# Re-timing of the weight splits, block sums and effective-weight fold across the steps of a row, on the Pool, Activation and Vector engines

A Trainium2 kernel in raw Bass, reviewed for correctness before it was run.

## The reference

~~~python
import numpy as np
import jax
import jax.numpy as jnp
def _softmax(x, axis=-1):
    return jax.nn.softmax(x, axis=axis)
def _gelu(x):
    return jax.nn.gelu(x, approximate=True)
def _silu(x):
    return jax.nn.silu(x)
def _sigmoid(x):
    return jax.nn.sigmoid(x)
def _layernorm(x, axis=-1, eps=1e-05):
    m = jnp.mean(x, axis=axis, keepdims=True)
    v = jnp.var(x, axis=axis, keepdims=True)
    return (x - m) / jnp.sqrt(v + eps)
def _scatter_add(tgt, idx, src, axis=0):
    return tgt.at[idx].add(src)
def _segment_sum(src, seg, n):
    return jax.ops.segment_sum(src, seg, n)
kernel_name = 'mk_cond_resid_d2_seqx_r4_eee6aa'
def setup_inputs(seed: int=0):
    np.random.seed(seed)
    _w = jnp.asarray
    def _rec_inputs():
        import jax
        import jax.numpy as jnp
        _rk = jax.random.key(seed)
        x = 7.22e-05 + 1 * jax.random.normal(jax.random.fold_in(_rk, 1), (8, 512, 256), jnp.float32)
        _lenS = 512 - jax.random.randint(jax.random.fold_in(_rk, 7), (8,), 0, max(1, 512 // 4) + 1, jnp.int32)
        _lenS2 = 512 - jax.random.randint(jax.random.fold_in(_rk, 8), (8,), 0, max(1, 512 // 4) + 1, jnp.int32)
        cond_8 = -0.104238 + 1.01173 * jax.random.normal(jax.random.fold_in(_rk, 11), (8, 8), jnp.float32)
        return (x, cond_8)
    x, cond_8 = _rec_inputs()
    def _L0_cond_setup():
        import jax, jax.numpy as jnp
        import numpy as np
        TOP_K = 2
        NUM_MOE_LAYERS = 12
        def _gemma_mlp(x, gate_w, up_w, down_w):
            g = jnp.einsum('bsh,hi->bsi', x, gate_w)
            u = jnp.einsum('bsh,hi->bsi', x, up_w)
            return jnp.einsum('bsi,ih->bsh', jax.nn.gelu(g, approximate=True) * u, down_w)
        key = jax.random.key(seed)
        ks = jax.random.split(key, 8)
        B, S, H, I, E = (32, 64, 256, 1024, 8)
        std = 0.02
        return {'x': jax.random.normal(ks[0], (B, S, H), jnp.float32), 'router_logits': jax.random.normal(ks[1], (B, E), jnp.float32), 'skill_gate': jax.random.normal(ks[2], (E, H, I), jnp.float32) * std, 'skill_up': jax.random.normal(ks[3], (E, H, I), jnp.float32) * std, 'skill_down': jax.random.normal(ks[4], (E, I, H), jnp.float32) * std, 'shared_gate': jax.random.normal(ks[5], (H, I), jnp.float32) * std, 'shared_up': jax.random.normal(ks[6], (H, I), jnp.float32) * std, 'shared_down': jax.random.normal(ks[7], (I, H), jnp.float32) * std}
    _L0_cond_all = _L0_cond_setup()
    _L0_cond_in = {k: v for k, v in _L0_cond_all.items() if k in ('skill_gate', 'skill_up', 'skill_down', 'shared_gate', 'shared_up', 'shared_down')}
    del _L0_cond_all
    def _L1_cond_setup():
        import jax, jax.numpy as jnp
        import numpy as np
        R = 16
        ALPHA = 32.0
        SCALING = ALPHA / R
        key = jax.random.key(seed)
        ks = jax.random.split(key, 6)
        B, T, C, O, E = (16, 375, 256, 256, 8)
        x = jax.random.normal(ks[0], (B, T, C), dtype=jnp.float32)
        w = jax.random.uniform(ks[1], (B, E), dtype=jnp.float32)
        W_base = jax.random.normal(ks[2], (O, C), dtype=jnp.float32) * 0.02
        b_base = jax.random.normal(ks[3], (O,), dtype=jnp.float32) * 0.02
        As = jax.random.normal(ks[4], (E, R, C), dtype=jnp.float32) * 0.02
        Bs = jax.random.normal(ks[5], (E, O, R), dtype=jnp.float32) * 0.02
        return {'x': x, 'w': w, 'W_base': W_base, 'b_base': b_base, 'As': As, 'Bs': Bs}
    _L1_cond_all = _L1_cond_setup()
    _L1_cond_in = {k: v for k, v in _L1_cond_all.items() if k in ('W_base', 'b_base', 'As', 'Bs')}
    del _L1_cond_all
    return {'x': x, 'cond_8': cond_8, 'L0_cond_skill_gate': _L0_cond_in['skill_gate'], 'L0_cond_skill_up': _L0_cond_in['skill_up'], 'L0_cond_skill_down': _L0_cond_in['skill_down'], 'L0_cond_shared_gate': _L0_cond_in['shared_gate'], 'L0_cond_shared_up': _L0_cond_in['shared_up'], 'L0_cond_shared_down': _L0_cond_in['shared_down'], 'L1_cond_W_base': _L1_cond_in['W_base'], 'L1_cond_b_base': _L1_cond_in['b_base'], 'L1_cond_As': _L1_cond_in['As'], 'L1_cond_Bs': _L1_cond_in['Bs']}
def reference(x, cond_8, L0_cond_skill_gate, L0_cond_skill_up, L0_cond_skill_down, L0_cond_shared_gate, L0_cond_shared_up, L0_cond_shared_down, L1_cond_W_base, L1_cond_b_base, L1_cond_As, L1_cond_Bs):
    import jax
    import jax.numpy as jnp
    def _L0_cond_ref(x, router_logits, skill_gate, skill_up, skill_down, shared_gate, shared_up, shared_down):
        import jax, jax.numpy as jnp
        import numpy as np
        TOP_K = 2
        NUM_MOE_LAYERS = 12
        def _gemma_mlp(x, gate_w, up_w, down_w):
            g = jnp.einsum('bsh,hi->bsi', x, gate_w)
            u = jnp.einsum('bsh,hi->bsi', x, up_w)
            return jnp.einsum('bsi,ih->bsh', jax.nn.gelu(g, approximate=True) * u, down_w)
        B = x.shape[0]
        E = skill_gate.shape[0]
        rw = jax.nn.softmax(router_logits.astype(jnp.float32), axis=-1)
        w, sel = jax.lax.top_k(rw, TOP_K)
        w = w / w.sum(axis=-1, keepdims=True)
        w = w.astype(x.dtype)
        scale = 1.0 / NUM_MOE_LAYERS
        w = scale * w + (1.0 - scale) * jax.lax.stop_gradient(w)
        dense_w = jnp.zeros((B, E), x.dtype).at[jnp.arange(B)[:, None], sel].add(w)
        def step(acc, params):
            g, u, d, we = params
            return (acc + we[:, None, None] * _gemma_mlp(x, g, u, d), None)
        out, _ = jax.lax.scan(step, jnp.zeros_like(x), (skill_gate, skill_up, skill_down, dense_w.T))
        out = out + _gemma_mlp(x, shared_gate, shared_up, shared_down)
        return out
    def _L1_cond_ref(x, w, W_base, b_base, As, Bs):
        import jax, jax.numpy as jnp
        import numpy as np
        R = 16
        ALPHA = 32.0
        SCALING = ALPHA / R
        out = jnp.einsum('btc,oc->bto', x, W_base) + b_base
        h = jnp.einsum('btc,erc->bter', x, As)
        lora = jnp.einsum('bter,eor,be->bto', h, Bs, w)
        return out + lora * SCALING
    x = x + _L0_cond_ref(x, cond_8, L0_cond_skill_gate, L0_cond_skill_up, L0_cond_skill_down, L0_cond_shared_gate, L0_cond_shared_up, L0_cond_shared_down)
    x = x + _L1_cond_ref(x, cond_8, L1_cond_W_base, L1_cond_b_base, L1_cond_As, L1_cond_Bs)
    return x
_drawn_inputs = setup_inputs
def setup_inputs(seed=0):
    import zlib
    import numpy as np
    out = dict(_drawn_inputs(seed))
    spreads = {}
    factors = {'L1_cond_b_base': 3.275}
    for name, (base, spread) in spreads.items():
        noise = np.random.default_rng([zlib.crc32(name.encode()), seed]).standard_normal(out[name].shape)
        drawn = base * np.exp(spread * noise) if base else spread * noise
        out[name] = jnp.asarray(drawn.astype(out[name].dtype))
    for name, factor in factors.items():
        out[name] = (out[name] * factor).astype(out[name].dtype)
    return out
~~~

## The kernel before

This version passed the check below.

Parts that the change does not touch are left out, as marked.

~~~python
from contextlib import ExitStack
import concourse.bass as bass
from concourse import mybir
ALU = mybir.AluOpType
ACT = mybir.ActivationFunctionType
AX_X = mybir.AxisListType.X
F32 = mybir.dt.float32
F32R = mybir.dt.float32r
U32 = mybir.dt.uint32
P = 128
TOP_K = 2
MOE_SCALE = 1.0 / 12
LORA_SCALE = 32.0 / 16
GATE, UP = 0, 1
S2, S3, S4, S1, A11, A22, A12 = range(7)
B11, B21, B22, T1, T2, T3, T4 = range(7)
A21, B12 = S1, T1
BLOCKS_A = [[A11, A12], [A21, A22]]
BLOCKS_B = [[B11, B12], [B21, B22]]
PRODUCTS = [(0, A11, B11, True), (2, S1, T1, True), (3, S3, T3, True), (1, S2, T2, True),
            (0, A12, B21, False), (2, S4, B22, False), (3, A22, T4, False)]
NP = len(PRODUCTS)
BANKS = [0, 2, 3, 1]
def cond_resid_kernel(nc, x, cond, skill_gate, skill_up, skill_down, shared_gate, shared_up,
                      shared_down, w_base, b_base, lora_a, lora_b, out):
    B, S, H = x.shape
    E, _, I = skill_gate.shape
    R = lora_a.shape[1]
    HC = H // P
    IC = I // P
    PAIRS = IC // 2
    PW = 2 * P
    TT = S // P
    K = TOP_K * IC
    Q = B // 2
    NU = Q * PAIRS
    assert HC == 2 and TT == 4 and E * R == P and H == 256 and S == 512 and E == 8
    assert PAIRS == 4 and Q == 4
    L1_STEP = 6
    CONST_STEP = 3
    BW_STEP = 5
    COEF_STEP = 13
    FOLD_STEP = 12
    W_EFF_STEP = 13
    W_EFF_LO_STEP = 14
    X_STEP = 12
    X_FIRST_STEP = 6
    X1_LO_STEP = 4
    TURN_STEP = 7
    SEVEN = [1, 2, 4, 5, 7]
    FIRST_SEVEN = SEVEN[2:]
    WHOLE_FIRST = len(SEVEN) - len(FIRST_SEVEN)
    NS = len(SEVEN)
    HS = S // 2
    with ExitStack() as ctx:
        def sb(name, shape, dt=F32):
            return ctx.enter_context(nc.sbuf_tensor(name, shape, dt))
        def psum(name):
            return ctx.enter_context(nc.psum_tensor(name, [P, 512], F32))
        def sem(name):
            return ctx.enter_context(nc.semaphore(name))
        wide = sb("wide", [P, PAIRS, 2 * 2 * NP * P], F32R)
        sh_dn = sb("sh_dn", [P, 2 * PAIRS * 2 * H], F32R)
        xc = [sb(f"xc{n}", [P, 2 * NP * S], F32R) for n in range(2)]
        inner_s = [sb(f"inner_{n}", [P, 4, S], F32R) for n in ("hi", "lo")]
        raw01 = sb("raw01", [P, 2, 6 * PW])
        xbuf = sb("xbuf", [P, 12 * PW])
        post = sb("post", [P, 11 * S])
        stage = sb("stage", [P, 2, HC * S])
        b_t = sb("b_t", [P, H])
        w_id = sb("w_id", [P, HC * H])
        w_eff = sb("w_eff", [P, HC * H])
        bias = sb("bias", [P, H])
        bias_t = sb("bias_t", [P, HC])
        ident = sb("ident", [P, P])
        logits = sb("logits", [P, B, E])
        top = sb("top", [P, B, 8])
        top_e = sb("top_e", [P, B, 8], U32)
        shifted = sb("shifted", [P, B, 8])
        expd = sb("expd", [P, B, 8])
        total = sb("total", [P, B])
        rtotal = sb("rtotal", [P, B])
        prob = sb("prob", [P, B, TOP_K])
        psumk = sb("psumk", [P, B])
        rpsumk = sb("rpsumk", [P, B])
        wk = sb("wk", [P, B, TOP_K])
        wk_rest = sb("wk_rest", [P, B, TOP_K])
        lora_w = sb("lora_w", [P, B])
        coef = sb("coef", [P, B, 3])
        coef_now = sb("coef_now", [P, 2, 3])
        table = sb("table", [P, 1])
        ring = [psum(f"ps_ring{i}") for i in range(4)]
        acc = [[psum(f"ps_acc{b}{m}") for m in range(HC)] for b in range(2)]
        ps_acc = acc[0]
        ps_misc = acc[1]
        last_bank = [acc[1][0], acc[1][1], ring[0], ring[1]]
        xt_dram = nc.dram_tensor("xt_scratch", [B, P, HC * S], F32, kind="Internal").ap()
        sh_dram = nc.dram_tensor("sh_scratch", [B, P, HC * S], F32, kind="Internal").ap()
        rights_dram = nc.dram_tensor("rights_scratch", [B - 1, P, 2 * NP * HS], F32, kind="Internal").ap()
        LO = 2 * NP * P
# ... lines 101 to 143 left out
        EX = 6 * PW
        GROUP = 3 * PW
# ... lines 146 to 273 left out
        b_t_done = sem("b_t_done")
        bw_ready = sem("bw_ready")
        w_eff_done = sem("w_eff_done")
        w_eff_ready = sem("w_eff_ready")
        o_ready = sem("o_ready")
        o_t_done = sem("o_t_done")
        ex_product = sem("ex_product")
        ex_copied = sem("ex_copied")
        ex_v_done = sem("ex_v_done")
        ex_u1_done = sem("ex_u1_done")
        ex_c_done = sem("ex_c_done")
        ex_c22_done = sem("ex_c22_done")
        ex_gelu = sem("ex_gelu")
        ex_mul = sem("ex_mul")
        ex_s1_made = sem("ex_s1_made")
        ex_s_made = sem("ex_s_made")
        ex_s_hi = sem("ex_s_hi")
        ex_s_split = sem("ex_s_split")
        gu_hi = sem("gu_hi")
        ex_t1_made = sem("ex_t1_made")
        ex_t_made = sem("ex_t_made")
        ex_t_hi = sem("ex_t_hi")
        ex_t_ready = sem("ex_t_ready")
        ident_zero = sem("ident_zero")
        ident_ready = sem("ident_ready")
        s1_made = sem("s1_made")
        s_made = sem("s_made")
        t_made = sem("t_made")
        v_done = sem("v_done")
        c22_done = sem("c22_done")
        base_ready = sem("base_ready")
        x_rows = x.rearrange("b (p t) h -> b p t h", t=TT)
        out_rows = out.rearrange("b (p t) h -> b p t h", t=TT)
        sk_gate = skill_gate.rearrange("e (c p) i -> e p c i", p=P)
        sk_up = skill_up.rearrange("e (c p) i -> e p c i", p=P)
        sk_down = skill_down.rearrange("e (j c p) h -> e j p c h", p=P, c=2)
        FIRST = [0, 2, 1, 3]
        FIRST_DONE = [[0, 4, 1, 5], [2, 6, 3, 7]]
        def nth(u, t):
            return 4 * u + (FIRST[t] if u == 0 else t) + 1
        def blocks(u, part, t):
            return (FIRST_DONE[part][t] if u == 0 else 8 * u + 4 * part + t) + 1
        def matrix_no(u, part):
            return 2 * (u - PAIRS) + part
        def products(u, part, n):
            return 8 * PAIRS + NP * matrix_no(u, part) + n + 1
        def rights(q, n):
            return 4 if q == 0 else 4 + NP * (q - 1) + n
        LEFT_BLOCKS = [3, 4, 6, 8]
        LEFT_SUMS = [5, 7, 9, 10]
        LAST_PARTS = [(c, slice(h * S // 2, (h + 1) * S // 2)) for c in range(2) for h in range(2)]
        SPLIT_FIRST = {0: 2, 2: 3, 5: 4, 7: 5, 8: 6, 12: 7, 13: 8, 14: 9}
        SPLIT_LATER = {1: 2, 6: 4, 7: 5, 8: 6, 12: 7, 13: 8, 14: 9}
        SUMS_FIRST = {4: 2, 7: 3, 12: 4, 14: 5}
        SUMS_LATER = {1: 1, 6: 2, 12: 4, 14: 5}
        def sevens_of(first):
            return FIRST_SEVEN if first else SEVEN
        def seventh(b, k, first):
            return sum(2 * pr < k for pr in sevens_of(first)) + (0 if first else b * NS - WHOLE_FIRST)
        def whole(b, k, first):
            now = k - 2 * sum(2 * pr < k for pr in sevens_of(first))
            return now if first else b * (K - 2 * NS) + 2 * WHOLE_FIRST + now
        def seven_no(b, n_s):
            return b * NS + n_s - WHOLE_FIRST
        block = ctx.enter_context(nc.Block())
        @block.sync
        def _(sp):
            sg = shared_gate.rearrange("(c p) i -> p c i", p=P)
            su = shared_up.rearrange("(c p) i -> p c i", p=P)
            sd = shared_down.rearrange("(j c p) h -> j p c h", p=P, c=2)
            def load_gate_up(j):
                cols = slice(j * PW, (j + 1) * PW)
                sp.dma_start(raw_part(j % 2, GATE), sg[:, :, cols]).then_inc(sh_landed[j], 16)
                sp.dma_start(raw_part(j % 2, UP), su[:, :, cols]).then_inc(sh_landed[j], 16)
            def load_down(j):
                sp.dma_start(raw_dn(j % 2).rearrange("p (c h) -> p c h", c=2), sd[j]).then_inc(dn_landed[j], 16)
            def load_routed(b, s, pairs):
                e = sp.value_load(top_e[0:1, b, s:s + 1], min_val=0, max_val=E - 1)
                gate = sk_gate[bass.ds(e, 1)].rearrange("e p c i -> (e p) c i")
                up = sk_up[bass.ds(e, 1)].rearrange("e p c i -> (e p) c i")
                down = sk_down[bass.ds(e, 1)].rearrange("e j p c h -> (e j) p c h")
                for j in pairs:
                    if s > 0:
                        sp.wait_ge(weights_ready, b * (TOP_K * PAIRS) + j + 1)
                    else:
                        sp.wait_ge(weights_ready, b * (TOP_K * PAIRS) - PAIRS + j + 1)
                    fill_slot(j, gate, up, down)
            def fill_slot(j, gate, up, down):
                cols = slice(j * PW, (j + 1) * PW)
                sp.dma_start(routed_part(j, GATE), gate[:, :, cols]).then_inc(raw_landed[j], 16)
                sp.dma_start(routed_part(j, UP), up[:, :, cols]).then_inc(raw_landed[j], 16)
                sp.dma_start(dn_of(raw[j]), down[j]).then_inc(raw_landed[j], 16)
            def load_x_blocks(b, blk):
                rows = x[b].rearrange("(a r t) h -> r t a h", r=32, t=TT)
                for c in range(HC):
                    for g in range(4):
                        h0 = c * P + 32 * g
                        sp.dma_start(blk[32 * g:32 * (g + 1), c, :].rearrange("r (t a h) -> r t a h", t=TT, h=32),
                                     rows[:, :, :, h0:h0 + 32]).then_inc(x_landed[b % 2], 16)
            def store_xt(qn, r):
                if qn == 0:
                    sp.wait_ge(xt0_in, 2 * r + 2)
                else:
                    sp.wait_ge(xt_in, 4 * (qn - 1) + 2 * r + 2)
                sp.dma_start(xt_dram[2 * qn + r], xbuf[:, r * 2 * S:(r + 1) * 2 * S]).then_inc(xt_stored[r], 16)
            def shared_place(q, n):
# ... lines 380 to 550 left out
        def _(pool):
            G = nc.gpsimd
# ... lines 553 to 590 left out
            for u in range(NU):
# ... lines 592 to 618 left out
                if u < PAIRS - 1:
                    pool.wait_ge(sh_landed[u + 1], 32)
                    pool.wait_ge(left_hi, LEFT_SUMS[u])
                    pool.wait_ge(left_ready, LEFT_SUMS[u])
                    left_sums(u + 1)
            def sums_of_weights(b, n_s, b_first=False):
                s_, j = divmod(SEVEN[n_s], PAIRS)
                st = seven_no(b, n_s)
                pool.wait_ge(raw_landed[j], b * (48 * TOP_K) + 48 * (s_ + 1))
                if not (b_first and SEVEN[n_s] == FIRST_SEVEN[0]):
                    pool.wait_ge(ex_s_split, st)
                v = gu_of(raw[j]).rearrange("p g (c i) -> p g c i", c=HC)
                a11, a12 = v[:, :, 0, P:PW], v[:, :, 1, P:PW]
                a21, a22 = v[:, :, 0, 0:P], v[:, :, 1, 0:P]
                s1, s2, s3, s4 = (s_tmp[:, :, n, :] for n in (S1, S2, S3, S4))
                G.tensor_tensor(s1, a21, a22, ALU.add).then_inc(ex_s1_made, 1)
                G.tensor_tensor(s3, a11, a21, ALU.subtract)
                pool.wait_ge(ex_s1_made, 2 * st + 1)
                G.tensor_tensor(s2, s1, a11, ALU.subtract).then_inc(ex_s1_made, 1)
                pool.wait_ge(ex_s1_made, 2 * st + 2)
                G.tensor_tensor(s4, a12, s2, ALU.subtract).then_inc(ex_s_made, 1)
            def ex_c22(b, n_s):
                st = seven_no(b, n_s)
                pool.wait_ge(ex_v_done, st + 1)
                pool.wait_ge(ex_u1_done, st + 1)
                for part in (GATE, UP):
                    half = slice(part * HS, (part + 1) * HS)
                    last = G.tensor_tensor(ex_v[:, half], ex_v[:, half], ex_u1[:, half], ALU.add)
                last.then_inc(ex_c22_done, 1)
            def row_sum(b):
                pool.wait_ge(xf_landed, b * 16 + 16)
                pool.wait_ge(base_landed, b * 16 + 16)
                for n in range(4):
                    part = slice(n * HS, (n + 1) * HS)
                    done = G.tensor_tensor(base[:, part], base[:, part], xf[:, part], ALU.add)
                done.then_inc(base_ready, 1)
            def row(b, first, last):
                if first:
                    row_sum(b)
                    pool.wait_ge(sh_stored, 16 * B)
                    sums_of_weights(b, 2, True)
                else:
                    ex_c22(b, 0)
                    ex_c22(b, 1)
                    sums_of_weights(b, 2)
                sums_of_weights(b, 3)
                if not first:
                    row_sum(b)
                ex_c22(b, 2)
                ex_c22(b, 3)
                sums_of_weights(b, 4)
                if not last:
                    sums_of_weights(b + 1, 0)
                ex_c22(b, 4)
                if not last:
                    sums_of_weights(b + 1, 1)
            row(0, True, False)
            with pool.Fori(1, B - 1) as i:
                row(i, False, False)
            row(B - 1, False, True)
        @block.tensor
        def _(pe):
            PASSES = [(0, 0), (0, 1), (1, 0)]
            def product(dst, left_, right_, start, stop, adds=False):
                for n, (a, b) in enumerate(PASSES):
                    last = pe.matmul(dst, left_[a], right_[b], start=start and n == 0,
                                     stop=stop and n == len(PASSES) - 1, skip_group_check=adds)
                return last
            def output(j, part, t, bank):
                for c in range(HC):
                    last = product(ring[bank][:], [left(j, hl, part, BLOCKS_A[t // 2][c]) for hl in range(2)],
                                   [right(0, hl, BLOCKS_B[c][t % 2]) for hl in range(2)], c == 0, c == HC - 1)
                last.then_inc(product_done, 1)
            def first_gate(r):
                for c in range(HC):
                    if r == 0:
                        pe.wait_ge(left_hi, c + 1)
                    pe.wait_ge(right_hi, 2 * r + c + 1)
                    for i, bank in ((0, 0), (1, 2)):
                        if r > 0 and c == 0:
                            pe.wait_ge(sh_gelu, i + 1)
                        pe.matmul(ring[bank][:], left(0, 0, GATE, BLOCKS_A[i][c]), right(0, 0, BLOCKS_B[c][r]),
                                  start=c == 0, stop=False)
                    if r == 0:
                        pe.wait_ge(left_ready, c + 1)
                    for i, bank in ((0, 0), (1, 2)):
                        pe.matmul(ring[bank][:], left(0, 1, GATE, BLOCKS_A[i][c]), right(0, 0, BLOCKS_B[c][r]),
                                  start=False, stop=False)
                    pe.wait_ge(right_ready, 2 * r + c + 1)
                    for i, bank in ((0, 0), (1, 2)):
                        last = pe.matmul(ring[bank][:], left(0, 0, GATE, BLOCKS_A[i][c]),
                                         right(0, 1, BLOCKS_B[c][r]), start=False, stop=c == HC - 1)
                        if c == HC - 1:
                            last.then_inc(product_done, 1)
            def first_unit():
                first_gate(0)
                pe.wait_ge(left_ready, LEFT_BLOCKS[0])
                output(0, UP, 0, 3)
                pe.wait_ge(x_landed[1], 16)
                for c in range(HC):
                    turn(acc[1][c], x_nat1, c)
                output(0, UP, 2, 1)
                first_gate(1)
                pe.wait_ge(sh_mul, 1)
                output(0, UP, 1, 3)
                pe.wait_ge(sh_mul, 2)
                output(0, UP, 3, 1)
# ... lines 726 to 979 left out
        def _(act):
# ... lines 981 to 1190 left out
                st = seven_no(b, n_s)
                act.wait_ge(ex_product, st * NP + 5)
                act.wait_ge(mul_done, whole(b, k, first))
                gelu_of(gelu[0][:, 0:HS], ring[0][:, 0:HS]).then_inc(ex_gelu, 1)
                act.wait_ge(ex_c_done, 2 * st + 1)
                gelu_of(gelu[0][:, HS:S], ex_c12[:, 0:HS]).then_inc(ex_gelu, 1)
                act.wait_ge(ex_c_done, 2 * st + 2)
                act.wait_ge(ex_c22_done, st + 1)
                gelu_of(gelu[1].rearrange("p (t n) -> p t n", t=2), ex_c2[:, :, 0:HS]).then_inc(ex_gelu, 1)
            def ex_inner_hi(b, k, n_s):
                st = seven_no(b, n_s)
                for i in range(2):
                    act.wait_ge(ex_mul, 3 * st + 2 + i)
                    act.wait_ge(down_done, b * K + k + i - 3)
                    take_hi(inner_s[0][:, k % 4 + i, :], inner[i]).then_inc(inner_hi, 1)
            def row(b, par, first, last):
                split_at = SPLIT_FIRST if first else SPLIT_LATER
                sums_at = SUMS_FIRST if first else SUMS_LATER
                def split_pair(pr):
                    seven = pr % (2 * PAIRS) in sevens_of(first and pr < 2 * PAIRS)
                    if pr >= 2 * PAIRS:
                        if not last:
                            split_routed(b + 1, 0, pr - 2 * PAIRS, seven, down_done, b * K + 2 * pr - 6)
                    elif pr >= PAIRS:
                        split_routed(b, 1, pr - PAIRS, seven, down_done, b * K + 2 * pr - 6)
                    elif first:
                        split_routed(b, 0, pr, seven, product_done, products(NU - PAIRS + pr, UP, NP - 1))
                    else:
                        split_routed(b, 0, pr, seven, down_done, b * K + 2 * pr - 6)
                def split_sums(n_s):
                    if n_s < NS:
                        split_sums_w(b, par, n_s, first)
                    elif not last:
                        split_sums_w(b + 1, 1 - par, n_s - NS, False)
                def fold_hi():
                    act.wait_ge(w_eff_done, b + 1)
                    take_hi(w_eff_s[0], w_eff[:]).then_inc(w_eff_hi, 1)
                for k in range(K):
                    if k // 2 in sevens_of(first):
                        if k % 2 == 0:
                            n_s = SEVEN.index(k // 2)
                            if k // 2 - 1 in sevens_of(first):
                                ex_inner_hi(b, k - 2, n_s - 1)
                            ex_copy_out(b, k, n_s, first)
                            if k == 2:
                                act.wait_ge(down_done, b * K)
                                split_routed_dn(3)
                                layer1_hi(b - 1)
                            if k in sums_at:
                                split_sums(sums_at[k])
                            if k in split_at:
                                split_pair(split_at[k])
                            if k == W_EFF_LO_STEP:
                                fold_hi()
                            ex_copy_u1(n_s, b)
                            ex_gelu_of(b, k, n_s, first)
                            if k // 2 + 1 not in sevens_of(first):
                                ex_inner_hi(b, k, n_s)
                        continue
                    act.wait_ge(gate_done, whole(b, k, first) + 1)
                    if k < 2 and first:
                        act.wait_ge(sh_mul, 4 * (NU - 1) + k + 1)
                    elif k // 2 - 1 in sevens_of(first) or k < 2:
                        act.wait_ge(ex_mul, 3 * seventh(b, k, first))
                    else:
                        act.wait_ge(mul_done, whole(b, k - 1, first))
                    gelu_of(gelu[k % 2], ring[k % 2][:]).then_inc(gelu_done, 1)
                    if k == L1_STEP + 1 and not first:
                        add_bias(b - 1)
                        split_sums(3)
                    if k in sums_at:
                        split_sums(sums_at[k])
                    if k in split_at:
                        split_pair(split_at[k])
                    if k == 0 and not first:
                        split_routed_gu(b, 0, 3, ex_product, (b * NS - WHOLE_FIRST) * NP).then_inc(gu_hi, 1)
                    if k == (BW_STEP if first else 0):
                        act.wait_ge(b_t_done, 1)
                        act.wait_ge(coef_ready, b + 1)
                        if not first:
                            act.wait_ge(fold_done, b)
                        nc.scalar.activation(bw_s[0], b_t[:], ACT.Identity, scale=coef_now[:, par, TOP_K:TOP_K + 1])\
                            .then_inc(bw_hi, 1)
                    act.wait_ge(mul_done, whole(b, k, first) + 1)
                    if k >= 4 or not first:
                        act.wait_ge(down_done, b * K + k - 3)
                    else:
                        act.wait_ge(sh_down_done, 2 * NU - 1 + k // 2)
                    take_hi(inner_s[0][:, k % 4, :], inner[k % 2]).then_inc(inner_hi, 1)
                    if first and k == 1:
                        acc0_to_stage(Q - 1)
                    if first and k == CONST_STEP:
                        act.wait_ge(layer1_landed, 6 * 16)
                        act.wait_ge(product_done, products(NU - 1, UP, NP - 1))
                        act.wait_ge(rights_stored, 32 * (Q - 1))
                        take_hi(a_s[0], a_nat).then_inc(a_hi, 1)
                    if k == (X_FIRST_STEP if first else X_STEP) and not last:
                        act.wait_ge(xf_landed, b * 16 + 32)
                        if first:
                            act.wait_ge(sums_stored, 16)
                            take_hi(x_cur(1, 0), xf).then_inc(x_hi, 1)
                        else:
                            act.wait_ge(ex_product, (b * NS - WHOLE_FIRST) * NP)
                            take_hi(x_cur(1 - par, 0)[:, HS:S], xf[:, HS:S]).then_inc(x_hi, 1)
            row(0, 0, True, False)
            with act.Fori(0, (B - 2) // 2) as i:
                row(i * 2 + 1, 1, False, False)
                row(i * 2 + 2, 0, False, False)
            row(B - 1, 1, False, True)
            for n, (c, cols) in enumerate(LAST_PARTS):
                act.wait_ge(x1_done, (B - 1) * 2 + n + 1)
                take_hi(x1_s[0][:, c, cols], x1[:, c * S:(c + 1) * S][:, cols]).then_inc(x1_hi, 1)
        @block.vector
        def _(dve):
            V = nc.vector
            def take_lo(dst, src, hi):
                return V.tensor_tensor(dst, src, hi.bitcast(F32), ALU.subtract)
            def split_left(j):
                dve.wait_ge(left_hi, LEFT_BLOCKS[j])
                take_lo(lefts(j, 1, slice(0, 2), S1, A12 + 1), raw4(j), lefts(j, 0, slice(0, 2), S1, A12 + 1))\
                    .then_inc(left_ready, 1)
            def split_sums(j):
                dve.wait_ge(left_hi, LEFT_SUMS[j])
                take_lo(lefts(j, 1, slice(0, 2), S2, S1 + 1), s_tmp, lefts(j, 0, slice(0, 2), S2, S1 + 1))\
                    .then_inc(left_ready, 1)
            def split_shared_down(j):
# ... lines 1317 to 1565 left out
                    inner_rest(b, k - 2)
                dve.wait_ge(ex_gelu, 3 * st + 1)
                dve.wait_ge(inner_ready, b * K + k)
                ex_inner(par, s, inner[0][:, 0:HS], gelu[0][:, 0:HS], ring[0][:, HS:S])
                dve.wait_ge(ex_product, st * NP + 6)
                dve.wait_ge(ex_u1_done, st + 1)
                V.tensor_tensor(ex_c12, ring[2][:], ex_u1, ALU.add).then_inc(ex_c_done, 1)
                dve.wait_ge(ex_product, st * NP + 7)
                V.tensor_tensor(ex_c21, ring[3][:], ex_u1, ALU.add).then_inc(ex_c_done, 1)
                dve.wait_ge(ex_gelu, 3 * st + 2)
                dve.wait_ge(ex_c_done, 2 * st + 1)
                ex_inner(par, s, inner[0][:, HS:S], gelu[0][:, HS:S], ex_c12[:, HS:S])
                dve.wait_ge(ex_gelu, 3 * st + 3)
                dve.wait_ge(ex_c_done, 2 * st + 2)
                dve.wait_ge(ex_mul, 3 * st + 2)
                ex_inner(par, s, inner[1].rearrange("p (t n) -> p t n", t=2),
                         gelu[1].rearrange("p (t n) -> p t n", t=2), ex_c2[:, :, HS:S])
            def row(b, par, first, last):
                split_at = SPLIT_FIRST if first else SPLIT_LATER
                sums_at = SUMS_FIRST if first else SUMS_LATER
                def split_pair(pr):
                    if pr < 2 * PAIRS:
                        split_routed(b, pr // PAIRS, pr % PAIRS, pr in sevens_of(first))
                    elif not last:
                        split_routed(b + 1, 0, pr - 2 * PAIRS, pr - 2 * PAIRS in SEVEN)
                def split_sums(n_s):
                    if n_s < NS:
                        split_sums_w(b, par, n_s)
                    elif not last:
                        split_sums_w(b + 1, 1 - par, n_s - NS)
                def fold_sum():
                    dve.wait_ge(fold_done, b + 1)
                    dve.wait_ge(w_id_done, HC)
                    V.tensor_tensor(w_eff[:], ps_misc[0][:], w_id[:], ALU.add).then_inc(w_eff_done, 1)
                def rest_of_x():
                    dve.wait_ge(x_hi, b + 2)
                    cols = slice(0, 2 * S) if first else slice(HS, S)
                    take_lo(x_cur(1 - par, 1)[:, cols], xf[:, cols], x_cur(1 - par, 0)[:, cols]).then_inc(x_ready, 1)
                for k in range(K):
                    s = k // IC
                    if k // 2 in sevens_of(first):
                        if k % 2 == 0:
                            ex_seven(b, par, k, SEVEN.index(k // 2), k // 2 - 1 in sevens_of(first), last and k + 2 == K)
                            if k == 2:
                                dve.wait_ge(weights_hi, b * (TOP_K * PAIRS) + 4)
                                take_lo(dn_of(ex_all(1, 3)), dn_of(raw[3]), dn_of(ex_all(0, 3))).then_inc(weights_ready, 1)
                            if k == X1_LO_STEP and not first:
                                fold_lo(b - 1)
                            elif k in sums_at:
                                split_sums(sums_at[k])
                            elif k in split_at and not (last and k + 2 == K):
                                split_pair(split_at[k])
                            if last and k + 2 == K:
                                inner_rest_of(b, k, 0)
                                inner_rest_of(b, k, 1)
                                fold_lo(b)
                            elif k // 2 + 1 not in sevens_of(first):
                                inner_rest(b, k)
                            if k == X1_LO_STEP and not first:
                                layer1_lo(b - 1)
                            elif k in sums_at and k in split_at:
                                split_pair(split_at[k])
                        continue
                    dve.wait_ge(gelu_done, whole(b, k, first) + 1)
                    dve.wait_ge(up_done, whole(b, k, first) + 1)
                    if k % 2 == 0 and not (k == 0 and first):
                        dve.wait_ge(inner_ready, b * K + k)
                    if k == 0:
                        if first:
                            dve.wait_ge(coef_done, 2)
                            V.tensor_copy(coef_now[:, 0, :], coef[:, 0, :]).then_inc(coef_ready, 1)
                        dve.wait_ge(coef_ready, b + 1)
                    if first and k < 2:
                        dve.wait_ge(sh_inner_hi, 4 * (NU - 1) + k + 1)
                    V.scalar_tensor_tensor(out=inner[k % 2], in0=gelu[k % 2], scalar=coef_now[:, par, s:s + 1],
                                           in1=ring[2 + k % 2][:], op0=ALU.mult, op1=ALU.mult)\
                        .then_inc(mul_done, 1)
                    if k == L1_STEP + 1 and not first:
                        turn_output(b - 1)
                        split_sums(3)
                    if k == 0 and not first:
                        dve.wait_ge(gu_hi, b)
                        take_lo(gu_of(ex_all(1, 3)), gu_of(raw[3]), gu_of(ex_all(0, 3)))
                    if k == 1 and not first:
                        layer1_sum(b - 1)
                    if k in sums_at:
                        split_sums(sums_at[k])
                    if k in split_at:
                        split_pair(split_at[k])
                    if k == (BW_STEP if first else 0):
                        dve.wait_ge(bw_hi, b + 1)
                        V.scalar_tensor_tensor(out=bw_s[1], in0=b_t[:], scalar=coef_now[:, par, TOP_K:TOP_K + 1],
                                               in1=bw_s[0].bitcast(F32), op0=ALU.mult, op1=ALU.subtract)\
                            .then_inc(bw_ready, 1)
                    if k % 2 == 1 and (k // 2 + 1 not in sevens_of(first) or (last and k + 3 == K)):
                        inner_rest(b, k - 1)
                    if first and k == 1:
                        acc1_to_stage(Q - 1)
                    if k == CONST_STEP and first:
                        layer1_constants()
                    if k == (X_FIRST_STEP if first else X_STEP) and not last:
                        rest_of_x()
                    if k == W_EFF_STEP:
                        fold_sum()
                    if k == COEF_STEP and not last:
                        V.tensor_copy(coef_now[:, 1 - par, :], coef[:, b + 1, :]).then_inc(coef_ready, 1)
            def last_lo(n):
                c, cols = LAST_PARTS[n]
                dve.wait_ge(x1_hi, (B - 1) * 2 + n + 1)
                take_lo(x1_s[1][:, c, cols], x1[:, c * S:(c + 1) * S][:, cols], x1_s[0][:, c, cols])\
                    .then_inc(x1_ready, 1)
            row(0, 0, True, False)
            with dve.Fori(0, (B - 2) // 2) as i:
                row(i * 2 + 1, 1, False, False)
                row(i * 2 + 2, 0, False, False)
            row(B - 1, 1, False, True)
            dve.wait_ge(base_ready, B)
            for c in range(HC):
                if c == 0:
                    dve.wait_ge(sum_done, B)
                else:
                    dve.wait_ge(down_done, B * K)
                for half in range(2):
                    cols = LAST_PARTS[2 * c + half][1]
                    V.tensor_tensor(x1[:, c * S:(c + 1) * S][:, cols], ps_acc[c][:, cols],
                                    base[:, c * S:(c + 1) * S][:, cols], ALU.add).then_inc(x1_done, 1)
                if c == 0:
                    last_lo(0)
                    last_lo(1)
            last_lo(2)
            last_lo(3)
            dve.wait_ge(out_landed, (B - 1) * 128)
            for t in range(TT):
                dve.wait_ge(l1_done, (B - 1) * 2 + t + 1)
                V.tensor_tensor(o_row[:, t, :], last_bank[t][:, 0:H], bias[:], ALU.add).then_inc(o_ready, 1)
_INS = ["x", "cond_8", "L0_cond_skill_gate", "L0_cond_skill_up", "L0_cond_skill_down", "L0_cond_shared_gate",
        "L0_cond_shared_up", "L0_cond_shared_down", "L1_cond_W_base", "L1_cond_b_base", "L1_cond_As",
        "L1_cond_Bs"]
def kernel(**inputs):
    import numpy as _np
    import concourse.bacc as _bacc
    from concourse import mybir as _mybir
    from concourse.bass_utils import run_bass_kernel_spmd as _run
    nc = _bacc.Bacc("TRN2", target_bir_lowering=False, num_devices=1)
    arrays, args = {}, []
    for name in _INS:
        a = _np.ascontiguousarray(inputs[name])
        arrays[f"in_{name}_dram"] = a
        args.append(nc.dram_tensor(f"in_{name}_dram", a.shape, _mybir.dt.from_np(a.dtype), kind="ExternalInput").ap())
    shape = inputs["x"].shape
    args.append(nc.dram_tensor("out_0_dram", shape, _mybir.dt.float32, kind="ExternalOutput").ap())
    cond_resid_kernel(nc, *args)
    r = _run(nc, [arrays], core_ids=[0])
    return r.results[0]["out_0_dram"]
~~~

## The change

The change evens out the work around the boundary between two rows of the routed loop. The block sums for the next row's first two seven-product pairs are made and split earlier. The splits of the next row's pairs 0 and 1 are gathered at step 14. Pair 3's gate/up split moves to step 1, and the fold of the effective layer-1 weight moves on the Vector engine from step 13 to step 14. The split tables may now hold a tuple of pairs, which `pairs_of` unpacks, and the arithmetic is meant to stay the same.

~~~diff
--- before.py
+++ after.py
@@ -40,9 +40,8 @@
     CONST_STEP = 3
     BW_STEP = 5
     COEF_STEP = 13
     FOLD_STEP = 12
-    W_EFF_STEP = 13
     W_EFF_LO_STEP = 14
     X_STEP = 12
     X_FIRST_STEP = 6
     X1_LO_STEP = 4
@@ -321,12 +320,14 @@
             return 4 if q == 0 else 4 + NP * (q - 1) + n
         LEFT_BLOCKS = [3, 4, 6, 8]
         LEFT_SUMS = [5, 7, 9, 10]
         LAST_PARTS = [(c, slice(h * S // 2, (h + 1) * S // 2)) for c in range(2) for h in range(2)]
-        SPLIT_FIRST = {0: 2, 2: 3, 5: 4, 7: 5, 8: 6, 12: 7, 13: 8, 14: 9}
-        SPLIT_LATER = {1: 2, 6: 4, 7: 5, 8: 6, 12: 7, 13: 8, 14: 9}
-        SUMS_FIRST = {4: 2, 7: 3, 12: 4, 14: 5}
-        SUMS_LATER = {1: 1, 6: 2, 12: 4, 14: 5}
+        SPLIT_FIRST = {0: 2, 2: 3, 5: 4, 7: 5, 8: 6, 12: 7, 14: (8, 9)}
+        SPLIT_LATER = {0: 2, 6: 4, 7: 5, 8: 6, 12: 7, 14: (8, 9)}
+        SUMS_FIRST = {4: 2, 7: 3, 12: 4, 13: 5}
+        SUMS_LATER = {0: 1, 6: 2, 12: 4, 13: 5}
+        def pairs_of(split):
+            return split if isinstance(split, tuple) else (split,)
         def sevens_of(first):
             return FIRST_SEVEN if first else SEVEN
         def seventh(b, k, first):
             return sum(2 * pr < k for pr in sevens_of(first)) + (0 if first else b * NS - WHOLE_FIRST)
@@ -668,11 +669,10 @@
                 ex_c22(b, 3)
                 sums_of_weights(b, 4)
                 if not last:
                     sums_of_weights(b + 1, 0)
+                    sums_of_weights(b + 1, 1)
                 ex_c22(b, 4)
-                if not last:
-                    sums_of_weights(b + 1, 1)
             row(0, True, False)
             with pool.Fori(1, B - 1) as i:
                 row(i, False, False)
             row(B - 1, False, True)
@@ -1238,9 +1238,10 @@
                                 layer1_hi(b - 1)
                             if k in sums_at:
                                 split_sums(sums_at[k])
                             if k in split_at:
-                                split_pair(split_at[k])
+                                for pr in pairs_of(split_at[k]):
+                                    split_pair(pr)
                             if k == W_EFF_LO_STEP:
                                 fold_hi()
                             ex_copy_u1(n_s, b)
                             ex_gelu_of(b, k, n_s, first)
@@ -1260,10 +1261,11 @@
                         split_sums(3)
                     if k in sums_at:
                         split_sums(sums_at[k])
                     if k in split_at:
-                        split_pair(split_at[k])
-                    if k == 0 and not first:
+                        for pr in pairs_of(split_at[k]):
+                            split_pair(pr)
+                    if k == 1 and not first:
                         split_routed_gu(b, 0, 3, ex_product, (b * NS - WHOLE_FIRST) * NP).then_inc(gu_hi, 1)
                     if k == (BW_STEP if first else 0):
                         act.wait_ge(b_t_done, 1)
                         act.wait_ge(coef_ready, b + 1)
@@ -1613,9 +1615,12 @@
                                 fold_lo(b - 1)
                             elif k in sums_at:
                                 split_sums(sums_at[k])
                             elif k in split_at and not (last and k + 2 == K):
-                                split_pair(split_at[k])
+                                for pr in pairs_of(split_at[k]):
+                                    split_pair(pr)
+                            if k == W_EFF_LO_STEP:
+                                fold_sum()
                             if last and k + 2 == K:
                                 inner_rest_of(b, k, 0)
                                 inner_rest_of(b, k, 1)
                                 fold_lo(b)
@@ -1623,9 +1628,10 @@
                                 inner_rest(b, k)
                             if k == X1_LO_STEP and not first:
                                 layer1_lo(b - 1)
                             elif k in sums_at and k in split_at:
-                                split_pair(split_at[k])
+                                for pr in pairs_of(split_at[k]):
+                                    split_pair(pr)
                         continue
                     dve.wait_ge(gelu_done, whole(b, k, first) + 1)
                     dve.wait_ge(up_done, whole(b, k, first) + 1)
                     if k % 2 == 0 and not (k == 0 and first):
@@ -1642,17 +1648,17 @@
                         .then_inc(mul_done, 1)
                     if k == L1_STEP + 1 and not first:
                         turn_output(b - 1)
                         split_sums(3)
-                    if k == 0 and not first:
+                    if k == 1 and not first:
                         dve.wait_ge(gu_hi, b)
                         take_lo(gu_of(ex_all(1, 3)), gu_of(raw[3]), gu_of(ex_all(0, 3)))
-                    if k == 1 and not first:
                         layer1_sum(b - 1)
                     if k in sums_at:
                         split_sums(sums_at[k])
                     if k in split_at:
-                        split_pair(split_at[k])
+                        for pr in pairs_of(split_at[k]):
+                            split_pair(pr)
                     if k == (BW_STEP if first else 0):
                         dve.wait_ge(bw_hi, b + 1)
                         V.scalar_tensor_tensor(out=bw_s[1], in0=b_t[:], scalar=coef_now[:, par, TOP_K:TOP_K + 1],
                                                in1=bw_s[0].bitcast(F32), op0=ALU.mult, op1=ALU.subtract)\
@@ -1664,10 +1670,8 @@
                     if k == CONST_STEP and first:
                         layer1_constants()
                     if k == (X_FIRST_STEP if first else X_STEP) and not last:
                         rest_of_x()
-                    if k == W_EFF_STEP:
-                        fold_sum()
                     if k == COEF_STEP and not last:
                         V.tensor_copy(coef_now[:, 1 - par, :], coef[:, b + 1, :]).then_inc(coef_ready, 1)
             def last_lo(n):
                 c, cols = LAST_PARTS[n]
~~~

## The check

The check is the build for the chip, then a run in the instruction-level simulator with its race detector on. The run must end, and the outputs must be finite and agree with the reference within bounds. The ways it can end:

A. it passes
B. a data race: two accesses to the same memory (SBUF, PSUM or DRAM) that nothing orders, a PSUM bank conflict among them
C. a semaphore race: a wait that different increments can meet, or an increment or clear that is not ordered with a wait and can change what the wait sees
D. deadlock or hang: instructions wait on each other for ever, whether the build finds the cycle, the simulator stops, or the run times out
E. NaN or inf turns up in an output or on the way
F. wrong values: finite, but they differ from the reference by more than the check allows
G. a read of memory that was never written or still holds another tile's data, or an access out of bounds
H. the build refuses the kernel: no space, an operand or instruction that the hardware rules do not allow, or a check of the builder such as low-precision accumulation
I. the chip stops the program with an error

## The review, before the run

With K = 16, later rows take the seven-product branch at k = 2–5, 8–11, 14 and 15. Row 0 takes it at 8–11, 14 and 15. Step 14 is therefore a seven step in every row, and part of the moved work lands there.

**Least trusted place: the fold at step 14.**
- The Vector engine's `fold_sum()` is the only visible increment of `w_eff_done`, once per row. It used to run at the end of the whole step 13, under `if k == W_EFF_STEP`. It now runs in the seven branch at k = 14, after `ex_seven(...)` has returned.
- Its consumer on the Activation engine did not move. At k = 14 that engine runs `ex_copy_out`, the splits, `fold_hi()`, `ex_copy_u1(n_s, b)` and then `ex_gelu_of(b, k, n_s, first)`.
- `fold_hi` begins with `act.wait_ge(w_eff_done, b + 1)`.

Numbers for row 0, k = 14:
- n_s = `SEVEN.index(7)` = 4, and st = `seven_no(0, 4)` = 0·5 + 4 − 2 = 2.
- The two earlier sevens (pairs 4 and 5) leave `ex_gelu` at 6.
- `ex_seven` on the Vector engine waits `dve.wait_ge(ex_gelu, 3 * st + 1)`, which is 7. It later waits `ex_u1_done` ≥ 3.
- The seventh `ex_gelu` increment comes from the first activation in `ex_gelu_of`. That sits behind `fold_hi` in the Activation stream.
- `fold_hi` needs `w_eff_done` ≥ 1, and the semaphore is still 0. Its increment sits behind `ex_seven` in the Vector stream.

Each engine waits for an instruction that the other has placed later in its own stream. The Trainium skill (Trainium Architecture — The Big Picture) says each engine has its own instruction stream and program counter and synchronises only through semaphores. Nothing can step around the two waits.

In the old order `fold_sum` preceded `ex_seven(14)`, so the wait was always met. The cycle depends on no data and no timing, and row 0 already contains it. The Pool engine's `ex_c22(0, 4)` then stalls on `ex_u1_done`, and the remaining engines run dry behind it.

**Pool order.** `sums_of_weights(b + 1, 1)` now precedes `ex_c22(b, 4)`.
- It needs `raw_landed[2]` of the next row. The `load_routed` wait for that load is `weights_ready` ≥ 8b + 7, which is pair 6, split at k = 8.
- It also needs the lo split of sum (b+1, 0), now at k = 13. Both come before step 14.
- The sync engine's order between those loads is not shown, so a small doubt remains.

**`s_tmp`.** The single buffer is guarded by `pool.wait_ge(ex_s_split, st)`, and the sequence of sums is unchanged. Safe.

**Sum destinations.** The old schedule already kept sums 0 and 1 outstanding together at k = 1. Two live now at k = 13 (sums 4 and 5), and again at k = 0. Before the k = 0 split the Activation engine has waited for `ex_mul` ≥ 3·`seventh(b, 0)`, so the previous row's products are finished.

**Pair 2 at k = 0.** The split waits for `down_done` ≥ 16b − 2, meaning steps 12 and 13 of the row before. Their inner values are released at the start of `ex_seven(14)`, and the same step's `take_hi` already needed step 12. Plausible, though the tensor engine's order is hidden.

**Reuse of `raw`.** Sum 5 reads `raw[1]` at k = 13, before pair 9's split at 14 releases the slot. Sum 1 precedes pair 2's split within k = 0. Safe.

**Counts.** `weights_hi` and `weights_ready` keep the order 2, 3, …, 9. `gu_hi` still gets one increment per later row, with producer and consumer both moved to k = 1.

**Branches.** Step 14 has left `sums_at`, so the Vector engine takes `elif k in split_at` and splits 8 and 9 once. The last row skips them. The later `elif k in sums_at and k in split_at` no longer fires at 14, so nothing is split twice.

**Shapes, dtypes and numerics.** The same operations run on the same views. No new operand form appears that the build would refuse.

Chances: A 3%, B 2%, C 1%, D 92%, E 0.5%, F 0.5%, G 0.5%, H 0.3%, I 0.2%.

Forecast: D.

## The result

The version deadlocked.

~~~text
DeadlockException: Deadlock detected!
simulate(): machine quiescent with 9 timeline(s) still parked — deadlock:
  core 0 I-1284: parked on SemWait { wait: SyncWait { sync_type: semaphore, id: 188, ant_name: Some("ex_u1_done"), wait_mode: sem_ge_imm, wait_value: Some(3), wait_reg: None }, receive_overhead_ns: 35 }
  core 0 I-1285: parked on DeviceAcquire { device: Engine { engine: Pool, component: WAIT_STAGE }, role: OTHER, parts: DeviceParts { mask: 65535, mode: 0 } }
  core 0 I-1287: parked on DeviceAcquire { device: Engine { engine: Pool, component: WAIT_STAGE }, role: OTHER, parts: DeviceParts { mask: 65535, mode: 0 } }
  core 0 I-3357: parked on SemWait { wait: SyncWait { sync_type: semaphore, id: 172, ant_name: Some("weights_ready"), wait_mode: sem_ge_imm, wait_value: Some(9), wait_reg: None }, receive_overhead_ns: 12 }
  core 0 I-5880: parked on SemWait { wait: SyncWait { sync_type: semaphore, id: 181, ant_name: Some("w_eff_done"), wait_mode: sem_ge_imm, wait_value: Some(1), wait_reg: None }, receive_overhead_ns: 8 }
  core 0 I-5882: parked on DeviceAcquire { device: Engine { engine: Activation, component: WAIT_STAGE }, role: OTHER, parts: DeviceParts { mask: 65535, mode: 0 } }
  core 0 I-5884: parked on DeviceAcquire { device: Engine { engine: Activation, component: WAIT_STAGE }, role: OTHER, parts: DeviceParts { mask: 65535, mode: 0 } }
  core 0 I-7817: parked on SemWait { wait: SyncWait { sync_type: semaphore, id: 191, ant_name: Some("ex_gelu"), wait_mode: sem_ge_imm, wait_value: Some(7), wait_reg: None }, receive_overhead_ns: 11 }
  core 0 I-8846: parked on SemWait { wait: SyncWait { sync_type: semaphore, id: 172, ant_name: Some("weights_ready"), wait_mode: sem_ge_imm, wait_value: Some(9), wait_reg: None }, receive_overhead_ns: 0 }
  Core 0: ACT waits for DVE, DVE waits for ACT.
  The program has branches, so an instruction said to be still to come may never run.
  Core 0: ACT is stuck at I-5880 (TensorCopy, kernel.py:982): w_eff_done (Sem181) is 0 and must be >= 1. DVE I-7837 (TensorTensor, kernel.py:1601) would add 1, but comes 12 instructions after I-7817, where DVE is stuck; 3 more instructions would add to it.
  Core 0: DVE is stuck at I-7817 (EventSemaphore, just before kernel.py:1548): ex_gelu (Sem191) is 6 and must be >= 7. ACT I-5885 (Activation, kernel.py:984) would add 1, but comes 3 instructions after I-5880, where ACT is stuck; 47 more instructions would add to it.
[cut]
~~~

## The repair

A later version passed the same check. Against the failing version:

~~~diff
--- before.py
+++ after.py
@@ -35,18 +35,19 @@
     Q = B // 2
     NU = Q * PAIRS
     assert HC == 2 and TT == 4 and E * R == P and H == 256 and S == 512 and E == 8
     assert PAIRS == 4 and Q == 4
     L1_STEP = 6
     CONST_STEP = 3
     BW_STEP = 5
     COEF_STEP = 13
     FOLD_STEP = 12
+    W_EFF_STEP = 13
     W_EFF_LO_STEP = 14
     X_STEP = 12
     X_FIRST_STEP = 6
     X1_LO_STEP = 4
     TURN_STEP = 7
     SEVEN = [1, 2, 4, 5, 7]
     FIRST_SEVEN = SEVEN[2:]
     WHOLE_FIRST = len(SEVEN) - len(FIRST_SEVEN)
     NS = len(SEVEN)
@@ -1235,24 +1236,26 @@
                             if k == 2:
                                 act.wait_ge(down_done, b * K)
                                 split_routed_dn(3)
                                 layer1_hi(b - 1)
                             if k in sums_at:
                                 split_sums(sums_at[k])
                             if k in split_at:
                                 for pr in pairs_of(split_at[k]):
                                     split_pair(pr)
-                            if k == W_EFF_LO_STEP:
+                            if k == W_EFF_LO_STEP and last:
                                 fold_hi()
                             ex_copy_u1(n_s, b)
                             ex_gelu_of(b, k, n_s, first)
                             if k // 2 + 1 not in sevens_of(first):
                                 ex_inner_hi(b, k, n_s)
+                            if k == W_EFF_LO_STEP and not last:
+                                fold_hi()
                         continue
                     act.wait_ge(gate_done, whole(b, k, first) + 1)
                     if k < 2 and first:
                         act.wait_ge(sh_mul, 4 * (NU - 1) + k + 1)
                     elif k // 2 - 1 in sevens_of(first) or k < 2:
                         act.wait_ge(ex_mul, 3 * seventh(b, k, first))
                     else:
                         act.wait_ge(mul_done, whole(b, k - 1, first))
                     gelu_of(gelu[k % 2], ring[k % 2][:]).then_inc(gelu_done, 1)
@@ -1612,19 +1615,19 @@
                                 dve.wait_ge(weights_hi, b * (TOP_K * PAIRS) + 4)
                                 take_lo(dn_of(ex_all(1, 3)), dn_of(raw[3]), dn_of(ex_all(0, 3))).then_inc(weights_ready, 1)
                             if k == X1_LO_STEP and not first:
                                 fold_lo(b - 1)
                             elif k in sums_at:
                                 split_sums(sums_at[k])
                             elif k in split_at and not (last and k + 2 == K):
                                 for pr in pairs_of(split_at[k]):
                                     split_pair(pr)
-                            if k == W_EFF_LO_STEP:
+                            if k == W_EFF_LO_STEP and not last:
                                 fold_sum()
                             if last and k + 2 == K:
                                 inner_rest_of(b, k, 0)
                                 inner_rest_of(b, k, 1)
                                 fold_lo(b)
                             elif k // 2 + 1 not in sevens_of(first):
                                 inner_rest(b, k)
                             if k == X1_LO_STEP and not first:
                                 layer1_lo(b - 1)
@@ -1665,18 +1668,20 @@
                             .then_inc(bw_ready, 1)
                     if k % 2 == 1 and (k // 2 + 1 not in sevens_of(first) or (last and k + 3 == K)):
                         inner_rest(b, k - 1)
                     if first and k == 1:
                         acc1_to_stage(Q - 1)
                     if k == CONST_STEP and first:
                         layer1_constants()
                     if k == (X_FIRST_STEP if first else X_STEP) and not last:
                         rest_of_x()
+                    if k == W_EFF_STEP and last:
+                        fold_sum()
                     if k == COEF_STEP and not last:
                         V.tensor_copy(coef_now[:, 1 - par, :], coef[:, b + 1, :]).then_inc(coef_ready, 1)
             def last_lo(n):
                 c, cols = LAST_PARTS[n]
                 dve.wait_ge(x1_hi, (B - 1) * 2 + n + 1)
                 take_lo(x1_s[1][:, c, cols], x1[:, c * S:(c + 1) * S][:, cols], x1_s[0][:, c, cols])\
                     .then_inc(x1_ready, 1)
             row(0, 0, True, False)
             with dve.Fori(0, (B - 2) // 2) as i:
~~~

## Which parts matter

Each of these was run through the same check:

- the repair without its part at lines 1621 to 1621 (from `if k == W_EFF_LO_STEP:`) of the failing version: failed with a data race ("RaceCondition: Single-core race (core 0) / READ(w_eff) without proper synchronization with prior op WRITE(w_eff) which is DVE instruction #851, but this READ is only synchronized with DVE instructions through #850. / Prior Instruction I-8774 : DVE TensorTensor wait:S[w_id_done]>=2 out=[dt.float32@w_eff_set:[[512, 128], [1, 512]]] in=[dt.float32@ps_acc10_set:[[512, 128], [1, 512]], dt.float32@w_id_set:[[512, 128], [1, 512]]] op=AluOpType.add  update:S[w_eff_done]++1")
- only the part of the repair at lines 44 to 44 (from `W_EFF_LO_STEP = 14`) of the failing version: deadlocked, as before
- only the part of the repair at lines 1244 to 1244 (from `if k == W_EFF_LO_STEP:`) of the failing version: deadlocked, as before
- only the part of the repair at lines 1250 to 1250 (from `continue`) of the failing version: deadlocked, as before
- only the part of the repair at lines 1621 to 1621 (from `if k == W_EFF_LO_STEP:`) of the failing version: deadlocked, as before
- the repair without its part at lines 1244 to 1244 (from `if k == W_EFF_LO_STEP:`) of the failing version: deadlocked, as before

## Why

**The fault.** The change moved the producer of `w_eff_done` on the Vector engine behind a wait, and the consumer on the Activation engine stayed where it was. Before, `fold_sum()` ran under `if k == W_EFF_STEP:`, in step 13. After, it runs under `if k == W_EFF_LO_STEP:` in the seven-product branch of step 14, behind the call to `ex_seven(...)`.

**Code order in row 0, step 14.**
- Activation: after `ex_copy_out` and the splits comes `fold_hi()`, opening with `act.wait_ge(w_eff_done, b + 1)`. Then come `ex_copy_u1(n_s, b)` and `ex_gelu_of(b, k, n_s, first)`, whose activations increment `ex_gelu`.
- Vector: `ex_seven` comes first, with `dve.wait_ge(ex_gelu, 3 * st + 1)`. Then comes `fold_sum()`, which increments `w_eff_done`.

**The numbers.** At k = 14 in row 0, n_s is 4 and st is 0·5 + 4 − 2 = 2, so the Vector wait is for 7. The two earlier seven-product pairs leave `ex_gelu` at 6. The Activation wait is for b + 1 = 1, and `w_eff_done` is 0.

The tool prints these values. ACT sits at I-5880 and the increment that DVE needs, I-5885, is 3 instructions later. DVE sits at I-7817 and the increment that ACT needs, I-7837, is 12 instructions later. So each engine waits for an instruction that the other has behind its own wait.

**The other parked waits are fallout.** `ex_u1_done` ≥ 3 is `pool.wait_ge(ex_u1_done, st + 1)` with st = 2, in `ex_c22(0, 4)`. Its producer, by name and place `ex_copy_u1`, lies behind `fold_hi`. The two waits for `weights_ready` ≥ 9 fit the split of pair 8, which the Vector engine now makes at step 14 behind `ex_seven`. The printed text does not say which engines hold those two.

**The repair.**
- In every row but the last, `fold_hi()` moves to the end of Activation's step 14, under `if k == W_EFF_LO_STEP and not last:`. The `ex_gelu` increments now precede the wait, so `ex_seven` can finish and `fold_sum()` can run.
- In the last row `fold_hi()` keeps its early place, under `and last`. There `fold_sum()` returns to step 13, ahead of `ex_seven`, which is the old safe order. This needs `W_EFF_STEP = 13` back.

This is a cure: it changes program order so that every wait has a reachable producer.

**What the part runs decide.** Each of the four parts run alone still deadlocked. The constant alone does nothing. The late `fold_hi` alone leaves the early one in front of `ex_gelu_of`. The full repair without the `and last` guard at line 1244 also deadlocked, so with the rest of this repair the early wait has to go in the rows before the last.

The repair without the guard at line 1621 raced on `w_eff`. The last row then runs `fold_sum()` at both 13 and 14, and the message says that a write of `w_eff`, most likely the second, is not ordered with a later read. That guard prevents a duplicate that the repair itself would create. It is needed for the split scheme and is not the cure of the cycle.

**Not involved.** The tuple split tables, `pairs_of`, the moved sums, the Pool reorder and the move of pair 3's gate/up split to step 1 all remain in the passing version.

**Not settled.** The messages of the single-part deadlocks are not printed. The race message does not name its reader; `fold_lo(b)`, which follows on the same engine, is likely, but its body is left out. Moving `fold_hi()` after `ex_gelu_of` in all rows, or returning `fold_sum()` to step 13 in all rows of this version, was not run.

## On a chip

It would hang on a chip too. Per the Trainium skill (Trainium Architecture — The Big Picture) each engine follows its own instruction stream and meets the others only at semaphores, and the two waits in the code can never be met. The Trainium skill (Debugging Trainium Hangs) lists unsatisfiable semaphore waits as a cause of kernel hangs, so the run would be expected to end in an execution timeout.

## The review in hindsight

The review named the fault, the engines, both semaphores and the values that the simulator later printed: `ex_gelu` at 6 against 7, and `w_eff_done` at 0 against 1.

The deciding step was to look for the consumer of the moved producer and notice that "Its consumer on the Activation engine did not move." It then laid both streams of step 14 out in code order and computed st = 2 for row 0. The stall of `ex_c22(0, 4)` on `ex_u1_done` was also foreseen.

The review did not work out that the split of pair 8, moved from step 13 to 14, now also stands behind `ex_seven`. Two parked waits for `weights_ready` ≥ 9 fit that. It is fallout, since the repair keeps that move and passes, so there is no real flaw in the argument.

## What to carry to other kernels

When a semaphore's producer moves later in one engine's stream, find every wait on that semaphore and list what the waiting engine does after it. If the producer now stands behind a wait that needs those later instructions, and no other increment can meet either wait, the two engines lock, whatever the data. Two blocks guarded by the same step number on two engines are not thereby in a safe order, so compare their positions inside the step. When such a block is moved for some trips only, guard the old and new places against each other: here a fold left in both places raced on `w_eff`.
